# A change to a kernel

A Trainium2 kernel in raw Bass. Each change is traced through the code before it is run; then its result is given, and at the end why.

## The inputs

From the reference program:

~~~python
kernel_name = 'mk_seq_postln_d1_jaxref_r4_2a5f77'
_drawn_inputs = setup_inputs
def setup_inputs(seed: int=0):
    np.random.seed(seed)
    _w = jnp.asarray
    def _L0_attn_setup():
        import jax, jax.numpy as jnp
        import numpy as np
        D_MODEL = 256
        N_HEADS = 16
        KV_HEADS = 4
        D_HEAD = D_MODEL // N_HEADS
        EPS = 1.1920929e-07
        def _rope_factor(n, d_head):
            i = jnp.arange(d_head)
            theta = jnp.power(10000.0, -2.0 * (i // 2).astype(jnp.float32) / d_head)
            pos = jnp.arange(n, dtype=jnp.float32)
            ang = pos[:, None] * theta[None, :]
            cos = jnp.cos(ang)
            sin = jnp.sin(ang) * jnp.where(jnp.arange(n) % 2 == 0, -1.0, 1.0)[:, None]
            return cos + sin
        key = jax.random.key(seed)
        ks = jax.random.split(key, 6)
        b, n = (2, 512)
        s = 1.0 / np.sqrt(D_MODEL)
        return {'x': jax.random.normal(ks[0], (b, n, D_MODEL), dtype=jnp.float32), 'w_q': jax.random.normal(ks[1], (D_MODEL, D_MODEL), dtype=jnp.float32) * s, 'w_k': jax.random.normal(ks[2], (D_MODEL, KV_HEADS * D_HEAD), dtype=jnp.float32) * s, 'w_v': jax.random.normal(ks[3], (D_MODEL, KV_HEADS * D_HEAD), dtype=jnp.float32) * s, 'w_o': jax.random.normal(ks[4], (D_MODEL, D_MODEL), dtype=jnp.float32) * s, 'norm_w': jnp.ones((D_MODEL,), dtype=jnp.float32)}
    _L0_attn_in = _L0_attn_setup()
    def _L0_ffn_setup():
        import jax, jax.numpy as jnp
        import numpy as np
        EPS = 1e-05
        key = jax.random.key(seed)
        kx, kw, kb = jax.random.split(key, 3)
        B, S, K, N = (8, 2048, 256, 256)
        x = jax.random.normal(kx, (B, S, K), dtype=jnp.float32)
        W = jax.random.normal(kw, (N, K), dtype=jnp.float32) * 0.02
        weight_scale = jnp.maximum(jnp.max(jnp.abs(W), axis=1, keepdims=True) / 127.0, EPS)
        weight_int8 = jnp.clip(jnp.round(W / weight_scale), -128, 127).astype(jnp.int8)
        bias = jax.random.normal(kb, (N,), dtype=jnp.float32) * 0.01
        return {'x': x, 'weight_int8': weight_int8, 'weight_scale': weight_scale, 'bias': bias}
    _L0_ffn_in = _L0_ffn_setup()
    _d = {'L0_attn_x': _L0_attn_in['x'], 'L0_attn_w_q': _L0_attn_in['w_q'], 'L0_attn_w_k': _L0_attn_in['w_k'], 'L0_attn_w_v': _L0_attn_in['w_v'], 'L0_attn_w_o': _L0_attn_in['w_o'], 'L0_attn_norm_w': _L0_attn_in['norm_w'], 'L0_ffn_weight_int8': _L0_ffn_in['weight_int8'], 'L0_ffn_weight_scale': _L0_ffn_in['weight_scale'], 'L0_ffn_bias': _L0_ffn_in['bias']}
    _x0 = _d['L0_attn_x']
    _d['L0_attn_x'] = jax.random.normal(jax.random.fold_in(jax.random.key(seed), 1), (8, 1024, 256), dtype=_x0.dtype)
    del _x0
    return _d
def setup_inputs(seed=0):
    import zlib
    import numpy as np
    out = dict(_drawn_inputs(seed))
    spreads = {'L0_attn_norm_w': (1.0, 0.6)}
    factors = {'L0_ffn_bias': 5.845}
    for name, (base, spread) in spreads.items():
        noise = np.random.default_rng([zlib.crc32(name.encode()), seed]).standard_normal(out[name].shape)
        drawn = base * np.exp(spread * noise) if base else spread * noise
        out[name] = jnp.asarray(drawn.astype(out[name].dtype))
    for name, factor in factors.items():
        out[name] = (out[name] * factor).astype(out[name].dtype)
    return out
~~~

## The kernel

This version passes the check below. Parts that the changes do not touch are left out, as marked.

~~~python
P = 128
NB, SEQ, DM = 8, 1024, 256
NH, NKV, DH = 16, 4, 16
TILES = SEQ // P
HALVES = DM // P
UNITS = NH // NKV
CHUNK = 512
NPART = 6
KROWS = NPART * DH
SROWS = KROWS + 3
VW = 32
NEG = -3.0e38
RMS_EPS, LN_EPS, Q_EPS = 1.1920929e-07, 1e-05, 1e-05
MAGIC = 12582912.0
STEPS_OF_UNIT = [(c, kt) for c in range(SEQ // CHUNK) for kt in range(4 * (c + 1))]
UNIT_STEPS = len(STEPS_OF_UNIT)
STEPS = UNITS * UNIT_STEPS
def step_of(n):
    u, s = divmod(n, UNIT_STEPS)
    c, kt = STEPS_OF_UNIT[s]
    q0 = max(0, kt * P - c * CHUNK)
    return u, c, kt, q0, kt >= 4 * c
DIAGS_OF_UNIT = [i for i, (c, kt) in enumerate(STEPS_OF_UNIT) if kt >= 4 * c]
DIAGS = UNITS * len(DIAGS_OF_UNIT)
def diags_before(n):
    u, s = divmod(n, UNIT_STEPS)
    return u * len(DIAGS_OF_UNIT) + sum(d < s for d in DIAGS_OF_UNIT)
# ... lines 28 to 38 left out
MAX_BANKS = max_banks()
NMB = len(MAX_BANKS)
RING = 3
assert UNIT_STEPS * NKV % RING == 0
JRING = 4
SLOTS = NKV
PV_SLOT = 1
OUT_HEAD, JOB_HEAD, SIDE_HEAD = 2, 0, 2
LEADS = [14, 12, 12, 14]
FIRST_LEAD = 10
STEP_ROOM = 384
PE_ROOM = {"xT": 60, "kv": 180, "q": 180, "vT": 60, "out": 60, "sT": 60, "wo": 180}
DVE_ROOM = {"kv": 160, "q": 160, "out": 160, "wo": 400}
MAX_STEP = 8
OUT_STEPS = 2, 6
ST_STEPS = 3, 5, 9, 11
WO_STEPS = 4, 7, 10, 12
XT_STEPS = 13, 15, 16, 17
KV_STEPS = 19, 21
Q_STEPS = 22, 23, 25, 27
VT_STEP = 24
JOBS = {}
def put(step, kind, i, of=0):
    assert step not in JOBS
    JOBS[step] = (kind, i, of)
# ... lines 64 to 80 left out
RESULT_LAG = 6
SUMSQ_STEP = 3
RMS_STEP = 7
SCALE_STEPS = [8, 9, 14, 16]
PART_STEPS = [22, 23, 24, 25, 27, 30]
FIRST_JOBS = [("xT", 0), ("xT", 1), ("xT", 2), ("xT", 3), ("kv", 0), ("kv", 1), ("q", 0), ("q", 1), ("vT", 0),
              ("q", 2), ("q", 3)]
LAST_STEPS = 43, 44, 45, 46
LAST_JOBS = ("sT", 0), ("wo", 0), ("sT", 1), ("wo", 1)
W_LOADS = 6 * HALVES + 1
BUILT, INITS = 3, 2
LN_STEP = 13
NORM_STEP = 18
AMAX_STEP = 21
LAST_MAX = max(JOBS)
assert JOBS[LAST_MAX][0] == "max" and LAST_MAX + 2 < STEPS
NJOB = {"xT": 4, "kv": 2, "q": 4, "vT": 1, "max": UNITS, "out": 2 * UNITS, "sT": 4, "wo": 4}
def banks_at(n, first=False):
    def room(i):
        return CHUNK - step_of(i)[3] + STEP_ROOM + PE_ROOM.get(kind_at(i), 0) - DVE_ROOM.get(kind_at(i - 1), 0)
    def kind_at(i):
        return JOBS[i][0] if i in JOBS else ""
# ... lines 103 to 144 left out
ENTRIES = job_ring()
PLACE = {entry: at for at, entry in enumerate(ENTRIES)}
def attention_ffn(nc, x, w_q, w_k, w_v, w_o, norm_w, w8, wscale, bias, rope, out):
# ... lines 148 to 150 left out
    ALU, ACT, AX = mybir.AluOpType, mybir.ActivationFunctionType, mybir.AxisListType
    F32, BF16, I32 = mybir.dt.float32, mybir.dt.bfloat16, mybir.dt.int32
    with ExitStack() as ctx:
        def sb(name, shape, dt=F32):
            return ctx.enter_context(nc.sbuf_tensor(name, shape, dt))
        def sem(name):
            return ctx.enter_context(nc.semaphore(name))
        rows = sb("rows", [P, NB, TILES, DM])
        w_q_sb = sb("w_q_sb", [P, HALVES, DM])
        w_kv_sb = sb("w_kv_sb", [P, HALVES, P])
        w_o_sb = sb("w_o_sb", [P, HALVES, DM])
        norm_sb = sb("norm_sb", [P, HALVES])
        rope_sb = sb("rope_sb", [P, SEQ])
# ... lines 164 to 175 left out
        inv_rms = sb("inv_rms", [P, TILES])
        junk = sb("junk", [P, 2, DM], BF16)
        xn = sb("xn", [P, 2, 2, DM])
# ... lines 179 to 181 left out
        parts = sb("parts", [P, 2, 3, SEQ], BF16)
        qst = [sb(f"qst{h}", [SROWS, 8, SEQ], BF16) for h in range(HALVES)]
        kst = [sb(f"kst{p}", [SROWS, NKV, SEQ], BF16) for p in range(2)]
# ... lines 185 to 192 left out
        w8_sb = prob[:, 0].bitcast(I32).rearrange("p (h n) w -> p h (n w)", h=HALVES)
# ... lines 194 to 217 left out
        ps_t = ctx.enter_context(nc.psum_tensor("ps_t", [P, RING, CHUNK], F32))
        ps_m = ctx.enter_context(nc.psum_tensor("ps_m", [P, JRING, CHUNK], F32))
        ps_o = ctx.enter_context(nc.psum_tensor("ps_o", [P, CHUNK], F32))
        banks_a = [ps_t[:, 0], ps_t[:, 1], ps_t[:, 2], ps_o[:, :]]
        banks_b = [ps_m[:, g] for g in range(JRING)]
        def ring_bank(kind, b, i):
            return ps_m[:, PLACE[kind, b, i] % JRING]
        def first_bank(n):
            return (banks_a[:3] + banks_b)[n % 7]
        scratch = nc.dram_tensor("scratch", [3, P, 3, SEQ], BF16).ap()
        w_in = sem("w_in")
        x0_in = sem("x0_in")
        x1_in = sem("x1_in")
        x_in = sem("x_in")
        built = sem("built")
        scaled = sem("scaled")
        inited = sem("inited")
        w8T_full = sem("w8T_full")
        w8T_done = sem("w8T_done")
        sumsq_done = sem("sumsq_done")
        rms_done = sem("rms_done")
        xn_done = sem("xn_done")
        full = {k: sem(f"full_{k}") for k in NJOB}
        free = {k: sem(f"free_{k}") for k in NJOB}
        free_v = sem("free_v")
        part1 = sem("part1")
        part2 = sem("part2")
        rest_done = sem("rest_done")
        part3 = sem("part3")
        parts_out = sem("parts_out")
        k_in = sem("k_in")
        q_in = [sem(f"q{u}_in") for u in range(UNITS)]
        first_out = sem("first_out")
        bank_full = sem("bank_full")
        bank_read = sem("bank_read")
        max_done = sem("max_done")
        max_chain = sem("max_chain")
        max_in = sem("max_in")
        scores = sem("scores")
        exped = sem("exped")
# ... lines 258 to 288 left out
        block = ctx.enter_context(nc.Block())
        def every_batch(eng, body):
            for b in range(NB):
                body(b, b % 2, (b - 1) // 2 if b % 2 else b // 2, b == 0, b == NB - 1)
        def wait_apart(eng, semaphore, value):
            if not isinstance(value, int):
                value = eng.to_reg(value)
                eng.wait_ge(w_in, 16)
            eng.wait_ge(semaphore, value)
        def wait_read(eng, kind, i, b):
            eng.wait_ge(free[kind], b * NJOB[kind] + i + 1)
            if kind == "kv":
                eng.wait_ge(free_v, b * NJOB[kind] + i + 1)
        def wait_full(eng, kind, i, b):
            eng.wait_ge(full[kind], b * NJOB[kind] + i + 1)
        @block.sync
        def _(sp):
            sp.dma_start(rows[:, 0], x[0].rearrange("(t p) d -> p t d", p=P)).then_inc(x0_in, 16)
            for h in range(HALVES):
                half = slice(h * P, (h + 1) * P)
                sp.dma_start(w_q_sb[:, h], w_q[half]).then_inc(w_in, 16)
                sp.dma_start(w_kv_sb[:, h, 0:64], w_k[half]).then_inc(w_in, 16)
                sp.dma_start(w_kv_sb[:, h, 64:128], w_v[half]).then_inc(w_in, 16)
                sp.dma_start(w_o_sb[:, h], w_o[half]).then_inc(w_in, 16)
                sp.dma_start(w8_sb[:, h, 0:2 * DM], w8[half].bitcast(I32)).then_inc(w_in, 16)
                sp.dma_start(norm_sb[:, h:h + 1], norm_w[half].rearrange("(p o) -> p o", o=1)).then_inc(w_in, 16)
            sp.dma_start(rope_sb[:, :], rope).then_inc(w_in, 16)
            sp.dma_start(wscale_sb[:, :], wscale.rearrange("n o -> o n").to_broadcast([P, DM])).then_inc(const_in, 16)
            sp.dma_start(bias_sb[:, :], bias.rearrange("(o n) -> o n", o=1).to_broadcast([P, DM])).then_inc(const_in, 16)
            def load_x(batches, landed):
                for b in batches:
                    sp.dma_start(rows[:, b], x[b].rearrange("(t p) d -> p t d", p=P)).then_inc(landed, 16)
            def store_parts(sec, b):
                if b:
                    for landed in ((k_in,), q_in[0:2], q_in[2:4])[sec]:
                        sp.wait_ge(landed, b * 96)
                sp.wait_ge(part3, b * 6 + 2 * sec + 2)
                n = (NKV, 8, 8)[sec] * DH
                sp.dma_start(scratch[sec, 0:n], parts[0:n, sec % 2]).then_inc(parts_out, 16)
            def load_stack(stack, sec, heads, order, b, landed):
                sp.wait_ge(parts_out, b * 48 + 16 * sec + 16)
                for t, part in enumerate(order):
                    src = scratch[sec, heads.start * DH:heads.stop * DH, part].rearrange("(h d) n -> d h n", d=DH)
                    sp.dma_start(stack[t * DH:(t + 1) * DH, heads], src).then_inc(landed, 16)
            Q_ORDER, K_ORDER = (0, 0, 0, 1, 1, 2), (0, 1, 2, 0, 1, 0)
            def load_k(b, par):
                load_stack(kst[par], 0, slice(0, NKV), K_ORDER, b, k_in)
            def load_q(half, b):
                for j, heads in enumerate((slice(0, NKV), slice(NKV, 8))):
                    load_stack(qst[half], 1 + half, heads, Q_ORDER, b, q_in[2 * half + j])
            def load_max(u, b):
                wait_read(sp, "max", u, b)
                h0 = NKV * (u % 2)
                for s in range(3):
                    n = NKV * TILES
                    dst = qst[u // 2][KROWS + s:KROWS + s + 1, h0:h0 + NKV].rearrange("o h (t q) -> o (h t) q", q=P)
                    sp.dma_start(dst, max_rows[n * s:n * (s + 1), :]).then_inc(max_in, 16)
            store_parts(0, 0)
            load_k(0, 0)
            sp.wait_ge(part3, 4)
            for heads, out_ in ((slice(0, NKV), first_out), (slice(NKV, 8), parts_out)):
                at = slice(heads.start * DH, heads.stop * DH)
                sp.dma_start(scratch[1, at], parts[at, 1]).then_inc(out_, 16)
            for heads, out_, value, in_ in ((slice(0, NKV), first_out, 16, q_in[0]), (slice(NKV, 8), parts_out, 32, q_in[1])):
                sp.wait_ge(out_, value)
                for t, part in enumerate(Q_ORDER):
                    src = scratch[1, heads.start * DH:heads.stop * DH, part].rearrange("(h d) n -> d h n", d=DH)
                    sp.dma_start(qst[0][t * DH:(t + 1) * DH, heads], src).then_inc(in_, 16)
            store_parts(2, 0)
            load_x([1], x1_in)
            load_max(0, 0)
            def batch(b, par, prior, first, last):
                if not first:
                    wait_apart(sp, pv_done, b * STEPS)
                load_q(1, b)
                load_max(1, b)
                if first:
                    load_x(range(2, NB // 2), x_in)
                load_max(2, b)
                if first:
                    load_x(range(NB // 2, NB), x_in)
                if not last:
                    store_parts(0, b + 1)
                    load_k(b + 1, 1 - par)
                    store_parts(1, b + 1)
                    wait_apart(sp, pv_done, b * STEPS + 2 * UNIT_STEPS)
                    load_q(0, b + 1)
                load_max(3, b)
                if not last:
                    store_parts(2, b + 1)
                    load_max(0, b + 1)
            every_batch(sp, batch)
            def store_half(g, half):
                sp.wait_ge(o_done, g * 8 + 4 * half + (2 if g == NB - 1 and half else 4))
                if g == NB - 1 and half:
                    sp.wait_ge(o_last, 2)
                tiles = slice(4 * half, 4 * half + 4)
                sp.dma_start(out[g].rearrange("(t p) d -> p t d", p=P)[:, tiles], z[g % 4][:, tiles]).then_inc(z_free[g % 4], 16)
            for g in range(NB):
                store_half(g, 0)
                store_half(g, 1)
            for r in range(4):
                sp.wait_ge(z_free[r], NB // 4 * 32)
        @block.tensor
        def _(pe):
# ... lines 394 to 401 left out
            def job(kind, i, b, par, before, bank_, tail=False):
                if kind == "vT":
                    wait_apart(pe, free["kv"], b * 2 + 2)
                    pe.wait_ge(free_v, b * 2 + 2)
                if before:
                    wait_read(pe, *before)
                if kind == "xT":
                    pe.wait_ge(xn_done, b * 4 + i + 1)
                    for h in range(HALVES):
                        for t in range(2):
                            last = pe.transpose(bank_[:, (2 * h + t) * P:(2 * h + t + 1) * P],
                                                xn[:, i % 2, t, h * P:(h + 1) * P], ident[:, :])
                elif kind == "kv":
                    wait_read(pe, "xT", 3, b)
                    for h in range(HALVES):
                        last = pe.matmul(bank_, w_kv_sb[:, h], xnT[:, h, i * CHUNK:(i + 1) * CHUNK],
                                         start=h == 0, stop=h == HALVES - 1)
                elif kind == "q":
                    half, c = divmod(i, 2)
                    for h in range(HALVES):
                        last = pe.matmul(bank_, w_q_sb[:, h, half * P:(half + 1) * P],
                                         xnT[:, h, c * CHUNK:(c + 1) * CHUNK], start=h == 0, stop=h == HALVES - 1)
                elif kind == "vT":
                    for t in range(TILES):
                        last = pe.transpose(bank_[:, t * 64:(t + 1) * 64], qkv[64:128, 0, t * P:(t + 1) * P],
                                            ident[64:128, 64:128])
                elif kind == "max":
                    pe.wait_ge(max_chain, (b * UNITS + i) * 4 + 4)
                    last = pe.transpose(bank_.bitcast(BF16)[0:3 * NKV * TILES, 0:P],
                                        max_parts[:, :, :].rearrange("p s n -> p (s n)"), ident_bf[:, :])
                elif kind == "out":
                    pe.wait_ge(o_read, b * 8 + i + 1)
                    for t in range(4):
                        last = pe.transpose(bank_[:, t * P:(t + 1) * P], o_sb[:, t * P:(t + 1) * P], ident[:, :])
                elif kind == "sT":
                    wait_read(pe, "out", 6 if isinstance(b, int) and b == NB - 1 and i < 2 else 7, b)
                    for h in range(HALVES):
                        for t in range(2):
                            last = pe.transpose(bank_[:, (2 * h + t) * P:(2 * h + t + 1) * P],
                                                s_sb[:, 2 * i + t, h * P:(h + 1) * P], ident[:, :])
                elif kind == "wo":
                    wait_read(pe, "sT", i, b)
                    for t in range(2):
                        for h in range(HALVES):
                            last = pe.matmul(bank_[:, t * DM:(t + 1) * DM], (xnT[:, h, i * 2 * P:] if tail else sT[:, h])[:, t * P:(t + 1) * P],
                                             w_o_sb[:, h], start=h == 0, stop=h == HALVES - 1)
                last.then_inc(full[kind], 1)
            def bank(b, par, i):
                u, k = divmod(i, NMB)
                qt, heads, k0, length, _ = MAX_BANKS[k]
                if i % NMB == 0:
                    if u == 0:
                        pe.wait_ge(k_in, b * 96 + 96)
                    pe.wait_ge(q_in[u], b * 96 + 96)
                ring = ring_bank("bank", b, i)
                wait_place("bank", b, i)
                for n, j in enumerate(heads):
                    last = pe.matmul(ring[:, n * length:(n + 1) * length],
                                     qst[u // 2][0:KROWS, NKV * (u % 2) + j, qt * P:(qt + 1) * P],
                                     kst[par][0:KROWS, j, k0:k0 + length], start=True, stop=True)
                last.then_inc(bank_full, 1)
# ... lines 463 to 483 left out
                        wait_read(pe, "vT", 0, b)
                for j in range(NKV):
                    last = pe.matmul(ps_o[VW * j:VW * (j + 1), q0:CHUNK], vst[par][:, kt, j], prob[:, n % 3, j, q0:CHUNK],
                                     start=kt == 0, stop=kt == 4 * c + 3)
                last.then_inc(pv_done, 1)
            pe.wait_ge(built, 2)
            pe.wait_ge(scaled, 4)
            for n, (kind, i) in enumerate(FIRST_JOBS):
                job(kind, i, 0, 0, (*FIRST_JOBS[n - 7], 0) if n >= 7 else None, first_bank(n))
            pe.wait_ge(built, BUILT)
            for h in range(HALVES):
                for g in range(HALVES):
                    last = pe.transpose(ps_o[:, :].bitcast(BF16)[:, (2 * h + g) * P:(2 * h + g + 1) * P],
                                        w8_bf[:, g, h * P:(h + 1) * P], ident_bf[:, :])
            last.then_inc(w8T_full, 1)
            before = ("q", 3, 0)
            wait_read(pe, *before)
            pe.wait_ge(inited, INITS)
            for i in range(NMB + FIRST_LEAD):
                bank(0, 0, i)
                if i == NMB + 3:
                    wait_place("max", 0, 0)
                    job("max", 0, 0, 0, None, ring_bank("max", 0, 0))
            for head in range(NKV):
                scores_t(0, 0, 0, head)
            def batch(b, par, prior, first, last):
                jobs = jobs_of(b, first, last)
                for n in range(STEPS):
                    for slot in range(SLOTS):
                        if n + 1 < STEPS:
                            scores_t(b, par, n + 1, slot)
                        elif not last:
                            scores_t(b + 1, 1 - par, 0, slot)
                        if slot == PV_SLOT:
                            if n:
                                times_v(b, par, n - 1)
                            elif not first:
                                times_v(b - 1, 1 - par, STEPS - 1)
                        for i in banks_at(n, first)[slot]:
                            if i < UNITS * NMB:
                                bank(b, par, i)
                            elif not last:
                                bank(b + 1, 1 - par, i - UNITS * NMB)
                    if n in jobs:
                        kind, i, of, other = jobs[n]
                        wait_place(kind, of, i)
                        job(kind, i, of, par ^ other, None, ring_bank(kind, of, i))
# ... lines 531 to 567 left out
        @block.scalar
        def _(act):
            def sumsq_pair(i, b, second):
                if second:
                    pass
                elif isinstance(b, int) and b == 0:
                    act.wait_ge(x0_in, 16)
                else:
                    if isinstance(b, int) and b == 1:
                        act.wait_ge(x1_in, 16)
                    else:
                        act.wait_ge(x_in, 16 * (NB - 2))
                    if i == 0:
                        act.wait_ge(rms_done, b)
                t = 2 * i + second
                if t >= 2 or not (isinstance(b, int) and b == 0):
                    act.wait_ge(sumsq_done, b * 8 + t - 1)
                act.activation(junk[:, t % 2], rows[:, b, t], ACT.Square, accum_out=sumsq[:, t:t + 1]).then_inc(sumsq_done, 1)
            def job(kind, i, b, par, bank_, tail=False):
                if kind not in ("xT", "kv", "vT", "max", "sT"):
                    return
                wait_full(act, kind, i, b)
                later = not (isinstance(b, int) and b == 0)
                if kind == "xT":
                    if later and i == 0:
                        wait_full(act, "q", 3, b - 1)
                    act.activation(xnT[:, :, 2 * i * P:2 * (i + 1) * P], bank_.rearrange("p (h n) -> p h n", h=HALVES),
                                   ACT.Copy).then_inc(free["xT"], 1)
                elif kind == "kv":
                    if later and i == 0:
                        act.wait_ge(rest_done, b * 6)
                        wait_full(act, "vT", 0, b - 1)
                    act.activation(qkv[64:128, 0, i * CHUNK:(i + 1) * CHUNK], bank_[64:128], ACT.Copy).then_inc(free_v, 1)
                elif kind == "vT":
                    act.activation(vst[par][:, :, :, 0:DH], bank_.rearrange("p (t j d) -> p t j d", t=TILES, d=DH),
                                   ACT.Copy).then_inc(free["vT"], 1)
                elif kind == "max":
                    if not (isinstance(b, int) and b == 0 and i == 0):
                        act.wait_ge(max_in, (b * UNITS + i) * 48)
                    act.activation(max_rows[:, :], bank_.bitcast(BF16)[0:3 * NKV * TILES, 0:P], ACT.Copy).then_inc(free["max"], 1)
                elif kind == "sT":
                    if not tail and not (isinstance(b, int) and b == 0 and i == 0):
                        act.wait_ge(full["wo"], b * 4 + i)
                    act.activation(xnT[:, :, i * 2 * P:(i + 1) * 2 * P] if tail else sT[:, :, :], bank_.rearrange("p (h n) -> p h n", h=HALVES),
                                   ACT.Copy).then_inc(free["sT"], 1)
            def first_part(h, b):
                sec, c = divmod(h, 2)
                if sec == 0:
                    act.wait_ge(free["kv"], b * 2 + c + 1)
                    act.wait_ge(free_v, b * 2 + c + 1)
                else:
                    act.wait_ge(free["q"], b * 4 + h - 1)
                if c == 0 and (sec == 2 or not (isinstance(b, int) and b == 0)):
                    act.wait_ge(parts_out, b * 48 + (0, -16, 16)[sec])
                cols = slice(c * CHUNK, (c + 1) * CHUNK)
                act.activation(parts[:, sec % 2, 0, cols], qkv[:, sec % 2, cols], ACT.Copy).then_inc(part1, 1)
            def second_part(h, b):
                sec, c = divmod(h, 2)
                act.wait_ge(rest_done, b * 6 + h + 1)
                cols = slice(c * CHUNK, (c + 1) * CHUNK)
                act.activation(parts[:, sec % 2, 1, cols], rest[:, cols], ACT.Copy).then_inc(part2, 1)
            def exp(b, n, head):
                u, c, kt, q0, _ = step_of(n)
# ... lines 631 to 634 left out
                act.activation(prob[:, n % 3, head, q0:CHUNK], ps_t[:, i % RING, q0:CHUNK], ACT.Exp,
                               scale=DH ** -0.5).then_inc(exped, 1)
            def read_output(b, i):
                u, c = divmod(i, 2)
                act.wait_ge(pv_done, b * STEPS + u * UNIT_STEPS + (4, UNIT_STEPS)[c])
                if not (isinstance(b, int) and b == 0 and i == 0):
                    act.wait_ge(full["out"], b * 8 + i)
                act.activation(o_sb[:, :], ps_o[:, :], ACT.Copy).then_inc(o_read, 1)
            def normalise(b, t, half=0):
                if t % 4 == 0:
                    act.wait_ge(ln_chain, b * 3 + 3 * half + 3)
                act.activation(rows[:, b, t], resid[:, t], ACT.Identity, scale=rstd[:, t:t + 1],
                               bias=shift[:, t:t + 1]).then_inc(y_done, 1)
            for i in range(4):
                sumsq_pair(i, 0, False)
                sumsq_pair(i, 0, True)
            def split_section(sec):
                for part in (first_part, second_part):
                    for h in (2 * sec, 2 * sec + 1):
                        part(h, 0)
            for n, (kind, i) in enumerate(FIRST_JOBS):
                job(kind, i, 0, 0, first_bank(n))
                if (kind, i) == ("kv", 1):
                    split_section(0)
                if (kind, i) == ("q", 1):
                    split_section(1)
            split_section(2)
            act.wait_ge(w8T_full, 1)
            act.activation(w8T[:, :, :], ps_o[:, :].bitcast(BF16)[:, 0:4 * P].rearrange("p (h n) -> p h n", h=HALVES),
                           ACT.Copy).then_inc(w8T_done, 1)
            job("max", 0, 0, 0, ring_bank("max", 0, 0))
            def batch(b, par, prior, first, last):
                jobs = jobs_of(b, first, last)
                for n in range(STEPS):
                    u, s = divmod(n, UNIT_STEPS)
                    for head in range(NKV):
                        exp(b, n, head)
                        if head == OUT_HEAD:
                            if s == 5:
                                read_output(b, 2 * u)
                            if s == 1 and u:
                                read_output(b, 2 * u - 1)
                            if n == 1 and not first:
                                read_output(b - 1, 7)
                        if head == JOB_HEAD and n - 2 in jobs:
                            kind, i, of, other = jobs[n - 2]
                            job(kind, i, of, par ^ other, ring_bank(kind, of, i))
                        if not last and head in (SIDE_HEAD, 3) and 0 <= n - SUMSQ_STEP < 4:
                            sumsq_pair(n - SUMSQ_STEP, b + 1, head == 3)
                        if not last and head == SIDE_HEAD and n - 1 in PART_STEPS:
                            second_part(PART_STEPS.index(n - 1), b + 1)
                        if not last and head == 3 and n in PART_STEPS:
                            first_part(PART_STEPS.index(n), b + 1)
                        if not first and head in (SIDE_HEAD, 3) and 0 <= n - NORM_STEP < 4:
                            normalise(b - 1, 2 * (n - NORM_STEP) + (head == 3))
# ... lines 690 to 736 left out
        def _(dve):
            def job(kind, i, b, par, bank_):
                if kind not in ("kv", "q", "out", "wo"):
                    return
                wait_full(dve, kind, i, b)
                if kind == "kv":
                    if i == 0 and not (isinstance(b, int) and b == 0):
                        dve.wait_ge(rest_done, b * 6)
                    cols = slice(i * CHUNK, (i + 1) * CHUNK)
                    dve.tensor_tensor(qkv[0:64, 0, cols], bank_[0:64], rope_sb[0:64, cols], ALU.mult).then_inc(free["kv"], 1)
                elif kind == "q":
                    half, c = divmod(i, 2)
                    cols = slice(c * CHUNK, (c + 1) * CHUNK)
                    if i == 2:
                        dve.wait_ge(rest_done, b * 6 + 2)
                        wait_full(dve, "vT", 0, b)
                    dve.tensor_tensor(qkv[:, 1 - half, cols], bank_, rope_sb[:, cols], ALU.mult).then_inc(free["q"], 1)
                elif kind == "out":
                    u, c = divmod(i, 2)
                    o = bank_.rearrange("p (t j w) -> p t j w", t=4, w=VW)
                    if b or i:
                        dve.wait_ge(free["out"], b * 8 + i)
                    dve.reciprocal(denom_inv[:, :, :], o[:, :, :, DH]).then_inc(denom, 1)
                    dve.wait_ge(denom, b * 8 + i + 1)
                    dst = s_sb[:, 4 * c:4 * c + 4, 4 * DH * u:4 * DH * (u + 1)].rearrange("p t (j d) -> p t j d", d=DH)
                    dve.tensor_tensor(dst, o[:, :, :, 0:DH], denom_inv[:, :, :].unsqueeze(3).broadcast_to([P, 4, NKV, DH]),
                                      ALU.mult).then_inc(free["out"], 1)
                elif kind == "wo":
                    if i == 0 and not (isinstance(b, int) and b == 0):
                        dve.wait_ge(y_done, b * 8)
                    dve.scalar_tensor_tensor(out=resid[:, 2 * i:2 * i + 2], in0=rows[:, b, 2 * i:2 * i + 2], scalar=2.0,
                                             in1=bank_.rearrange("p (t n) -> p t n", t=2), op0=ALU.mult,
                                             op1=ALU.add).then_inc(free["wo"], 1)
                    wait_read(dve, "wo", i, b)
                    for t in (2 * i, 2 * i + 1):
                        last = dve.bn_stats(stats[:, t], resid[:, t])
                    last.then_inc(stats_done, 1)
                    if i == 0 and not (isinstance(b, int) and b == 0):
                        wait_apart(dve, ln_chain, b * 3)
                    wait_apart(dve, stats_done, b * 4 + i + 1)
                    for t in (2 * i, 2 * i + 1):
                        last = dve.bn_aggr(mean_var[:, t], stats[:, t])
                    last.then_inc(mv_done, 1)
            def bank(b, i):
                u, k = divmod(i, NMB)
                qt, heads, k0, length, diag = MAX_BANKS[k]
                wait_apart(dve, bank_full, b * UNITS * NMB + i + 1)
                if k == 0 and not (isinstance(b, int) and b == 0 and i == 0):
                    wait_apart(dve, max_done, b * UNITS + u)
                n = len(heads)
                view = ring_bank("bank", b, i)[:, 0:n * length].rearrange("p (j k) -> p j k", j=n)
                table = maxes[:, :, :].rearrange("p (j t) s -> p j t s", j=NKV)[:, heads[0]:heads[0] + n, qt]
                if diag:
                    if i >= 2 or b:
                        dve.wait_ge(bank_read, b * UNITS * NMB + i - 1)
                    for m in range(n):
                        last = dve.tensor_tensor_reduce(masked[:, i % 2, m * length:(m + 1) * length], view[:, m, :],
                                                        causal[:, CHUNK - length:CHUNK], 1.0, NEG, ALU.add, ALU.max,
                                                        table[:, m, 1:2])
                else:
                    last = dve.tensor_reduce(table[:, :, 0:1], view, AX.X, ALU.max)
                last.then_inc(bank_read, 1)
                if k == NMB - 1:
                    dve.wait_ge(bank_read, b * UNITS * NMB + i + 1)
                    if not (isinstance(b, int) and b == 0 and u == 0):
                        dve.wait_ge(max_chain, (b * UNITS + u) * 4)
                    dve.tensor_reduce(minus_max[:, :], maxes[:, :, :], AX.X, ALU.max, negate=True).then_inc(max_done, 1)
# ... lines 804 to 815 left out
            def remainder(h, b):
# ... lines 817 to 819 left out
                if h >= 2 or not (isinstance(b, int) and b == 0):
                    dve.wait_ge(part3, b * 6 + h - 1)
                dve.tensor_tensor(rest[:, cols], qkv[:, sec % 2, cols], parts[:, sec % 2, 0, cols], ALU.subtract).then_inc(rest_done, 1)
            def third_part(h, b):
                sec, c = divmod(h, 2)
                cols = slice(c * CHUNK, (c + 1) * CHUNK)
                dve.wait_ge(part2, b * 6 + h + 1)
                dve.tensor_tensor(parts[:, sec % 2, 2, cols], rest[:, cols], parts[:, sec % 2, 1, cols], ALU.subtract).then_inc(part3, 1)
            dve.wait_ge(w_in, W_LOADS * 16)
            for h in range(HALVES):
                for w in (w_q_sb, w_kv_sb):
                    dve.tensor_scalar(w[:, h], w[:, h], norm_sb[:, h:h + 1], None, ALU.mult).then_inc(scaled, 1)
            for p in range(2):
                dve.memset(vst[p][:, :, :, DH:VW], 0.0)
                dve.memset(kst[p][KROWS:SROWS, :, :], 1.0)
            dve.memset(maxes[:, :, :], NEG)
            dve.memset(magic_sb[:, :], MAGIC)
            dve.memset(minus_magic[:, :], -MAGIC)
            dve.memset(amax[:, :], 0.0).then_inc(inited, 1)
            dve.wait_ge(inited, 1)
            for p in range(2):
                last = dve.memset(vst[p][:, :, :, DH:DH + 1], 1.0)
            last.then_inc(inited, 1)
            for n, (kind, i) in enumerate(FIRST_JOBS):
                job(kind, i, 0, 0, first_bank(n))
                if (kind, i) in (("kv", 1), ("q", 1), ("q", 3)):
                    h = 2 * (("kv", 1), ("q", 1), ("q", 3)).index((kind, i))
                    remainder(h, 0)
                    remainder(h + 1, 0)
                    third_part(h, 0)
# ... lines 850 to 852 left out
            def batch(b, par, prior, first, last):
                jobs = jobs_of(b, first, last)
                for n in range(STEPS):
                    if n - 1 in jobs:
                        kind, i, of, other = jobs[n - 1]
                        job(kind, i, of, par ^ other, ring_bank(kind, of, i))
                    for slot in range(SLOTS):
                        for i in banks_at(n, first)[slot]:
                            if i < UNITS * NMB:
                                bank(b, i)
                            elif not last:
                                bank(b + 1, i - UNITS * NMB)
                    if not first and 0 <= n - AMAX_STEP < 4:
                        row_amax(n - AMAX_STEP, b - 1)
# ... lines 867 to 926 left out
        def _(pool):
# ... lines 928 to 937 left out
            def rms(b):
                wait_apart(pool, sumsq_done, b * 8 + 8)
                pool.tensor_scalar(meansq[:, :], sumsq[:, :], 1.0 / DM, RMS_EPS, ALU.mult, ALU.add).then_inc(rms_chain, 1)
                pool.wait_ge(rms_chain, b + 1)
                pool.tensor_tensor(inv_rms[:, :], meansq[:, :], minus_half[:, :], ALU.pow).then_inc(rms_done, 1)
            def scale_rows(i, b):
                if i == 0:
                    pool.wait_ge(rms_done, b + 1)
                if i >= 2 or not (isinstance(b, int) and b == 0):
                    pool.wait_ge(full["xT"], b * 4 + i - 1)
                t = slice(2 * i, 2 * i + 2)
                pool.tensor_tensor(xn[:, i % 2], rows[:, b, t], inv_rms[:, t].unsqueeze(2).broadcast_to([P, 2, DM]),
                                   ALU.mult).then_inc(xn_done, 1)
# ... lines 951 to 962 left out
            def split_max(b, u):
                n = b * UNITS + u
                if not (isinstance(b, int) and b == 0 and u == 0):
                    wait_apart(pool, full["max"], n)
                wait_apart(pool, max_done, n + 1)
                pool.tensor_copy(max_parts[:, 0], minus_max[:, :]).then_inc(max_chain, 1)
                pool.wait_ge(max_chain, n * 4 + 1)
                pool.tensor_tensor(max_rest[:, :], minus_max[:, :], max_parts[:, 0], ALU.subtract).then_inc(max_chain, 1)
                wait_apart(pool, max_chain, n * 4 + 2)
                pool.tensor_copy(max_parts[:, 1], max_rest[:, :]).then_inc(max_chain, 1)
                pool.wait_ge(max_chain, n * 4 + 3)
                pool.tensor_tensor(max_parts[:, 2], max_rest[:, :], max_parts[:, 1], ALU.subtract).then_inc(max_chain, 1)
            def layer_norm(mv, out_rstd, out_shift, chain, done, value, ready, n, parts_done, tiles=slice(0, TILES)):
                wait_apart(pool, done, value)
                pool.tensor_scalar(var_eps[:, tiles], mv[:, tiles, 1], LN_EPS, None, ALU.add).then_inc(chain, 1)
                pool.wait_ge(chain, n * 3 + 1)
                for sem_, value in ready:
                    pool.wait_ge(sem_, value)
                pool.tensor_tensor(out_rstd[:, tiles], var_eps[:, tiles], minus_half[:, tiles], ALU.pow).then_inc(chain, 1)
                pool.wait_ge(chain, n * 3 + 2)
                pool.tensor_tensor(minus_mean[:, tiles], mv[:, tiles, 0], out_rstd[:, tiles], ALU.mult).then_inc(ln_part, 1)
                wait_apart(pool, ln_part, parts_done)
                pool.tensor_scalar(out_shift[:, tiles], minus_mean[:, tiles], -1.0, 0.0, ALU.mult, ALU.add).then_inc(chain, 1)
            def first_norm(b):
                layer_norm(mean_var, rstd, shift, ln_chain, mv_done, b * 4 + 4,
                           () if isinstance(b, int) and b == 0 else ((y_done, b * 8),), b, b + 1)
            def mask(b, n):
                u, c, kt, q0, _ = step_of(n)
                wait_apart(pool, exped, (b * STEPS + n + 1) * NKV)
                block_ = prob[:, n % 3, :, q0:q0 + P]
                pool.affine_select(out=block_, in_=block_, compare_op=ALU.is_ge, fill=0.0, base=0,
                                   pattern=[[0, NKV], [1, P]], channel_multiplier=-1).then_inc(maskd, 1)
            rms(0)
            for i in range(4):
                scale_rows(i, 0)
            pool.wait_ge(w_in, W_LOADS * 16)
            pool.tensor_copy(w8_bf[:, :, :], w8_sb[:, :, 0:2 * DM].rearrange("p h (n w) -> p h n w", w=2)[:, :, :, 0]).then_inc(built, 1)
            split_max(0, 0)
            def batch(b, par, prior, first, last):
                for n in range(STEPS):
                    u, s = divmod(n, UNIT_STEPS)
                    if step_of(n)[4]:
                        mask(b, n)
                    if s == MAX_STEP:
                        if u < UNITS - 1:
                            split_max(b, u + 1)
                        elif not last:
                            split_max(b + 1, 0)
                    if not last:
                        if n == RMS_STEP:
                            rms(b + 1)
                        if n in SCALE_STEPS:
                            scale_rows(SCALE_STEPS.index(n), b + 1)
                        if n in PART_STEPS:
                            remainder(PART_STEPS.index(n), b + 1)
                        if n - 1 in PART_STEPS:
                            third_part(PART_STEPS.index(n - 1), b + 1)
                    if not first and n == LN_STEP + 1:
                        first_norm(b - 1)
            every_batch(pool, batch)
            b = NB - 1
            def add_bias(g, i):
                pool.tensor_tensor(y_bias[:, i].rearrange("p (t n) -> p t n", t=2), rows[:, g, 2 * i:2 * i + 2],
                                   bias_sb[:, :].unsqueeze(1).broadcast_to([P, 2, DM]), ALU.add).then_inc(biased, 1)
            for half in range(2):
                layer_norm(mean_var, rstd, shift, ln_chain, mv_done, b * 4 + 2 * half + 2, ((y_done, b * 8),), b + half,
# ... lines 1029 to 1045 left out
            def second_norm(g):
                layer_norm(z_mean_var[g % 2], z_rstd[g % 2], z_shift[g % 2], fln_chain, z_mv, g * 4 + 4,
                           ((o_done, (g - 1) * 8),) if g >= 2 else (), g, NB + g + 2)
            every_batch(pool, ffn)
_INS = ["L0_attn_x", "L0_attn_w_q", "L0_attn_w_k", "L0_attn_w_v", "L0_attn_w_o", "L0_attn_norm_w",
        "L0_ffn_weight_int8", "L0_ffn_weight_scale", "L0_ffn_bias"]
def rope_table():
# ... lines 1053 to 1056 left out
    return np.ascontiguousarray(np.tile((np.cos(ang) + np.sin(ang) * sign).T, (P // DH, 1)).astype(np.float32))
def kernel(**inputs):
# ... lines 1059 to 1066 left out
        if a.dtype.kind in "iu":
            laid_out[name] = a.astype(_np.int64)
    laid_out["rope"] = rope_table()
    for name, a in laid_out.items():
        arrays[f"in_{name}_dram"] = a
        args.append(nc.dram_tensor(f"in_{name}_dram", a.shape, _mybir.dt.from_np(a.dtype), kind="ExternalInput").ap())
    args.append(nc.dram_tensor("out_0_dram", (NB, SEQ, DM), _mybir.dt.float32, kind="ExternalOutput").ap())
# ... lines 1074 to 1077 left out
~~~

## The check

Each version is built for the chip and then run in the instruction-level simulator with its race detector on. The run must end, and the outputs must be finite and agree with the reference within bounds. A version can fail by a data race, a semaphore race, a deadlock, NaN or inf, wrong values, a read of memory that it has not written, or a refusal by the build. The simulator fills memory that was never written with NaN and refuses most reads of bytes that still belong to an earlier tile.

## Change 1, to the kernel above

~~~diff
--- before.py
+++ after.py
@@ -87,7 +87,7 @@
               ("q", 2), ("q", 3)]
 LAST_STEPS = 43, 44, 45, 46
 LAST_JOBS = ("sT", 0), ("wo", 0), ("sT", 1), ("wo", 1)
-W_LOADS = 6 * HALVES + 1
+W_LOADS = 4 * HALVES
 BUILT, INITS = 3, 2
 LN_STEP = 13
 NORM_STEP = 18
@@ -226,7 +226,10 @@
             return (banks_a[:3] + banks_b)[n % 7]
         scratch = nc.dram_tensor("scratch", [3, P, 3, SEQ], BF16).ap()
         w_in = sem("w_in")
-        x0_in = sem("x0_in")
+        x0_in = [sem(f"x0_in{p}") for p in range(2)]
+        rope_in = sem("rope_in")
+        wo_in = sem("wo_in")
+        w8_in = sem("w8_in")
         x1_in = sem("x1_in")
         x_in = sem("x_in")
         built = sem("built")
@@ -237,6 +240,7 @@
         sumsq_done = sem("sumsq_done")
         rms_done = sem("rms_done")
         xn_done = sem("xn_done")
+        xn_odd = sem("xn_odd")
         full = {k: sem(f"full_{k}") for k in NJOB}
         free = {k: sem(f"free_{k}") for k in NJOB}
         free_v = sem("free_v")
@@ -303,16 +307,14 @@
             eng.wait_ge(full[kind], b * NJOB[kind] + i + 1)
         @block.sync
         def _(sp):
-            sp.dma_start(rows[:, 0], x[0].rearrange("(t p) d -> p t d", p=P)).then_inc(x0_in, 16)
+            for p in range(2):
+                t = slice(4 * p, 4 * p + 4)
+                sp.dma_start(rows[:, 0, t], x[0].rearrange("(t p) d -> p t d", p=P)[:, t]).then_inc(x0_in[p], 16)
+            sp.dma_start(rope_sb[:, :], rope).then_inc(rope_in, 16)
             for h in range(HALVES):
                 half = slice(h * P, (h + 1) * P)
-                sp.dma_start(w_q_sb[:, h], w_q[half]).then_inc(w_in, 16)
-                sp.dma_start(w_kv_sb[:, h, 0:64], w_k[half]).then_inc(w_in, 16)
-                sp.dma_start(w_kv_sb[:, h, 64:128], w_v[half]).then_inc(w_in, 16)
-                sp.dma_start(w_o_sb[:, h], w_o[half]).then_inc(w_in, 16)
-                sp.dma_start(w8_sb[:, h, 0:2 * DM], w8[half].bitcast(I32)).then_inc(w_in, 16)
-                sp.dma_start(norm_sb[:, h:h + 1], norm_w[half].rearrange("(p o) -> p o", o=1)).then_inc(w_in, 16)
-            sp.dma_start(rope_sb[:, :], rope).then_inc(w_in, 16)
+                sp.dma_start(w8_sb[:, h, 0:2 * DM], w8[half].bitcast(I32)).then_inc(w8_in, 16)
+                sp.dma_start(w_o_sb[:, h], w_o[half]).then_inc(wo_in, 16)
             sp.dma_start(wscale_sb[:, :], wscale.rearrange("n o -> o n").to_broadcast([P, DM])).then_inc(const_in, 16)
             sp.dma_start(bias_sb[:, :], bias.rearrange("(o n) -> o n", o=1).to_broadcast([P, DM])).then_inc(const_in, 16)
             def load_x(batches, landed):
@@ -344,7 +346,6 @@
                     dst = qst[u // 2][KROWS + s:KROWS + s + 1, h0:h0 + NKV].rearrange("o h (t q) -> o (h t) q", q=P)
                     sp.dma_start(dst, max_rows[n * s:n * (s + 1), :]).then_inc(max_in, 16)
             store_parts(0, 0)
-            load_k(0, 0)
             sp.wait_ge(part3, 4)
             for heads, out_ in ((slice(0, NKV), first_out), (slice(NKV, 8), parts_out)):
                 at = slice(heads.start * DH, heads.stop * DH)
@@ -406,7 +407,10 @@
                 if before:
                     wait_read(pe, *before)
                 if kind == "xT":
-                    pe.wait_ge(xn_done, b * 4 + i + 1)
+                    if b:
+                        pe.wait_ge(xn_done, b * 4 + i - 1)
+                    else:
+                        pe.wait_ge((xn_done, xn_odd)[i % 2], i // 2 + 1)
                     for h in range(HALVES):
                         for t in range(2):
                             last = pe.transpose(bank_[:, (2 * h + t) * P:(2 * h + t + 1) * P],
@@ -487,8 +491,9 @@
                                      start=kt == 0, stop=kt == 4 * c + 3)
                 last.then_inc(pv_done, 1)
             pe.wait_ge(built, 2)
-            pe.wait_ge(scaled, 4)
             for n, (kind, i) in enumerate(FIRST_JOBS):
+                if (kind, i) == ("kv", 0):
+                    pe.wait_ge(scaled, 4)
                 job(kind, i, 0, 0, (*FIRST_JOBS[n - 7], 0) if n >= 7 else None, first_bank(n))
             pe.wait_ge(built, BUILT)
             for h in range(HALVES):
@@ -499,6 +504,7 @@
             before = ("q", 3, 0)
             wait_read(pe, *before)
             pe.wait_ge(inited, INITS)
+            pe.wait_ge(wo_in, 32)
             for i in range(NMB + FIRST_LEAD):
                 bank(0, 0, i)
                 if i == NMB + 3:
@@ -571,7 +577,7 @@
                 if second:
                     pass
                 elif isinstance(b, int) and b == 0:
-                    act.wait_ge(x0_in, 16)
+                    act.wait_ge(x0_in[i // 2], 16)
                 else:
                     if isinstance(b, int) and b == 1:
                         act.wait_ge(x1_in, 16)
@@ -645,6 +651,12 @@
                     act.wait_ge(ln_chain, b * 3 + 3 * half + 3)
                 act.activation(rows[:, b, t], resid[:, t], ACT.Identity, scale=rstd[:, t:t + 1],
                                bias=shift[:, t:t + 1]).then_inc(y_done, 1)
+            for h in range(HALVES):
+                half = slice(h * P, (h + 1) * P)
+                act.dma_start(w_q_sb[:, h], w_q[half]).then_inc(w_in, 16)
+                act.dma_start(w_kv_sb[:, h, 0:64], w_k[half]).then_inc(w_in, 16)
+                act.dma_start(w_kv_sb[:, h, 64:128], w_v[half]).then_inc(w_in, 16)
+                act.dma_start(norm_sb[:, h:h + 1], norm_w[half].rearrange("(p o) -> p o", o=1)).then_inc(w_in, 16)
             for i in range(4):
                 sumsq_pair(i, 0, False)
                 sumsq_pair(i, 0, True)
@@ -658,6 +670,10 @@
                     split_section(0)
                 if (kind, i) == ("q", 1):
                     split_section(1)
+            act.wait_ge(parts_out, 16)
+            for t, part in enumerate((0, 1, 2, 0, 1, 0)):
+                keys = scratch[0, 0:NKV * DH, part].rearrange("(h d) n -> d h n", d=DH)
+                act.dma_start(kst[0][t * DH:(t + 1) * DH, 0:NKV], keys).then_inc(k_in, 16)
             split_section(2)
             act.wait_ge(w8T_full, 1)
             act.activation(w8T[:, :, :], ps_o[:, :].bitcast(BF16)[:, 0:4 * P].rearrange("p (h n) -> p h n", h=HALVES),
@@ -825,10 +841,6 @@
                 cols = slice(c * CHUNK, (c + 1) * CHUNK)
                 dve.wait_ge(part2, b * 6 + h + 1)
                 dve.tensor_tensor(parts[:, sec % 2, 2, cols], rest[:, cols], parts[:, sec % 2, 1, cols], ALU.subtract).then_inc(part3, 1)
-            dve.wait_ge(w_in, W_LOADS * 16)
-            for h in range(HALVES):
-                for w in (w_q_sb, w_kv_sb):
-                    dve.tensor_scalar(w[:, h], w[:, h], norm_sb[:, h:h + 1], None, ALU.mult).then_inc(scaled, 1)
             for p in range(2):
                 dve.memset(vst[p][:, :, :, DH:VW], 0.0)
                 dve.memset(kst[p][KROWS:SROWS, :, :], 1.0)
@@ -840,6 +852,18 @@
             for p in range(2):
                 last = dve.memset(vst[p][:, :, :, DH:DH + 1], 1.0)
             last.then_inc(inited, 1)
+            dve.wait_ge(w_in, W_LOADS * 16)
+            for h in range(HALVES):
+                for w in (w_q_sb, w_kv_sb):
+                    dve.tensor_scalar(w[:, h], w[:, h], norm_sb[:, h:h + 1], None, ALU.mult).then_inc(scaled, 1)
+            for i in (1, 3):
+                dve.wait_ge(rms_done, 1)
+                if i == 3:
+                    dve.wait_ge(full["xT"], 2)
+                t = slice(2 * i, 2 * i + 2)
+                dve.tensor_tensor(xn[:, 1], rows[:, 0, t], inv_rms[:, t].unsqueeze(2).broadcast_to([P, 2, DM]),
+                                  ALU.mult).then_inc(xn_odd, 1)
+            dve.wait_ge(rope_in, 16)
             for n, (kind, i) in enumerate(FIRST_JOBS):
                 job(kind, i, 0, 0, first_bank(n))
                 if (kind, i) in (("kv", 1), ("q", 1), ("q", 3)):
@@ -993,9 +1017,9 @@
                 pool.affine_select(out=block_, in_=block_, compare_op=ALU.is_ge, fill=0.0, base=0,
                                    pattern=[[0, NKV], [1, P]], channel_multiplier=-1).then_inc(maskd, 1)
             rms(0)
-            for i in range(4):
-                scale_rows(i, 0)
-            pool.wait_ge(w_in, W_LOADS * 16)
+            scale_rows(0, 0)
+            scale_rows(2, 0)
+            pool.wait_ge(w8_in, 32)
             pool.tensor_copy(w8_bf[:, :, :], w8_sb[:, :, 0:2 * DM].rearrange("p h (n w) -> p h n w", w=2)[:, :, :, 0]).then_inc(built, 1)
             split_max(0, 0)
             def batch(b, par, prior, first, last):
~~~

### Trace

1. The hunks in order.
- `W_LOADS` goes from 13 to 8.
- `x0_in` becomes a pair; `rope_in`, `wo_in`, `w8_in` and `xn_odd` are new semaphores.
- Sync: the x load of batch 0 splits into tiles 0-3 and 4-7; rope, w8 and w_o get their own semaphores; the w_q, w_k, w_v and norm loads leave this queue.
- Sync: `load_k(0, 0)` goes.
- PE: xT waits on `xn_done` or `xn_odd`; the `scaled` wait moves to before kv 0; `wo_in` 32 is awaited before the first banks.
- ACT: `sumsq_pair` waits on `x0_in[i // 2]`; eight weight loads are issued here; six copies into `kst[0]` are issued after `split_section(1)`, behind `parts_out` 16.
- DVE: weight scaling moves after the memsets; DVE writes `xn[:, 1]` for i = 1 and 3; it waits on `rope_in`.
- Pool: only `scale_rows(0, 0)` and `scale_rows(2, 0)` remain; the w8 copy waits on `w8_in` 32.

2. Weight counts. ACT issues, for h = 0 and 1, w_q, w_k, w_v and norm: 8 loads, so `w_in` ends at 128 = `W_LOADS * 16`. DVE waits for all of it before scaling. `w8_in` gets 2 x 16 and Pool waits 32; `wo_in` gets 2 x 16 and PE waits 32 before any `wo` job; `rope_in` gets 16 and DVE waits 16 before its first kv job. Each wait needs the full total, so no partial mix meets it. `wait_apart` waits on `w_in` only for non-int values, and `every_batch` passes ints.

3. x loads. Tile t = 2i + second. Pairs 0 and 1 read tiles 0-3 behind `x0_in[0]`; pairs 2 and 3 read tiles 4-7 behind `x0_in[1]`. One load feeds each semaphore. DVE has no direct x0 wait, but `rms_done` 1 follows Pool's `sumsq_done` 8, and the activations counted there followed both loads. `rows` and `inv_rms` are therefore written before the DVE reads.

4. Does the alternating xn scheme hang or overwrite? Pool writes slot 0 for i = 0 (`xn_done` 1). PE xT 0 waits `xn_done` 1 and raises `full["xT"]` to 1. Pool's i = 2 waits `full["xT"]` 1, then gives `xn_done` 2. DVE's i = 1 needs `rms_done` 1 and gives `xn_odd` 1; PE xT 1 takes it, making full 2. DVE's i = 3 waits full 2 and gives `xn_odd` 2; xT 3 takes it. PE xT 2 waits `xn_done` 2 = 2 // 2 + 1. No cycle: the `scaled` wait now stands at kv 0, and DVE raises `scaled` to 4 before its xn work.

5. Later batches. Batch 0 contributes 2 to `xn_done`, each later one 4. Batch 1, i = 0 needs 3, and the line gives 1*4 + 0 - 1 = 3. Batch 4, i = 2 needs 2 + 12 + 3 = 17, and gives 16 + 2 - 1 = 17. Batch 7, i = 3 needs 30, and gives 28 + 3 - 1 = 30. Pool's first slot 1 write in batch 1 waits `full["xT"]` 4, which follows xT 3 and thus DVE's last write.

6. Can `rms(1)` overwrite `inv_rms` under DVE's reads? It waits `sumsq_done` 16. ACT raises that in the batch loop, after its first xT jobs waited `full["xT"]` 4, which follows `xn_odd` 2. Ordered.

7. Operands. The DVE multiply reads `rows` and a broadcast of `inv_rms`, both fp32 SBUF from partition 0, so the start quadrants agree, as the Trainium skill asks on its VectorE page. The DMAs issued from ACT are plain copies without a cast, which HWDGE allows. `w8_sb` aliases `prob[:, 0]`; ACT's route to exp passes `w8T_full` 1, behind PE's `built` 3 wait, which includes Pool's w8 copy.

8. `kst[0]`. DVE's memset covers rows 96-98; the six copies cover rows 0-95. They raise `k_in` by 96, the value PE awaits before bank 0. Sync's `store_parts(0, 1)` waits `k_in` 96 before overwriting `scratch[0]`. That side is sound. What remains is whether `parts_out` 16 proves the store of section 0 has landed.

9. Increments on `parts_out` in the preamble. Before: sync ran `store_parts(0, 0)` (+16), then `load_k(0, 0)` with `sp.wait_ge(parts_out, b * 48 + 16 * sec + 16)`, that is 16. Only afterwards could it issue the heads 4-7 store of section 1 (+16, same semaphore). The removed call carried that wait.
After: sync issues the section 0 store once `part3` is 2, passes `sp.wait_ge(part3, 4)`, then issues the `first_out` store and `sp.dma_start(scratch[1, at], parts[at, 1]).then_inc(parts_out, 16)`. Nothing on sync asks for the first store to finish.

10. Does another engine supply the order through `part3` 4? That value comes from third parts of section 1, after `part2`, after ACT's first parts of section 1. `first_part` waits on `parts_out` only under `if c == 0 and (sec == 2 or ...)` for batch 0, so section 1 does not wait. The `second_part` and `third_part` lines shown wait on `rest_done` and `part2`. ACT's own new wait comes after `split_section(1)`, and nothing shown on DVE waits for it before `part3` 4. Part of DVE's `remainder` and the lines after its preamble `third_part` are left out; no printed line supplies the missing order.

11. So two stores can be in flight on `parts_out` while ACT executes `act.wait_ge(parts_out, 16)`. The DMA page of the Trainium skill says a semaphore shared by two DMAs in flight can reach its threshold through the later one's early engine increments, and that completion is not FIFO per issuing engine. The section 1 half has 4 x 16 = 64 partitions, as has section 0's `n` = 64. The wait for 16 can be met by the second store, or a mix, while `scratch[0]` is incomplete.
ACT would then copy stale keys into `kst[0]`. The same ambiguity touches `first_part(4, 0)`, whose wait is also 16 and guards its overwrite of `parts[:, 0]`. Sync's own wait for 32 is the sum of both and stays sound.

12. Weighing. Counts, xn handoff, weight arrival and key completion all close. The open place is `parts_out` 16, whose meaning depended on the wait inside the removed `load_k(0, 0)`. Overlap is possible on every schedule because no dependency excludes it, although the earlier store will usually land first and values may well come out right. A data race on `scratch[0]` follows from the same hole, but its root is one wait that two unordered increments can satisfy. The forecast is a semaphore race on `parts_out`.

Verdict before the run: it fails with a semaphore race (chance of passing: 17 in 100).

### Result

The version failed with a semaphore race.

~~~text
SemaphoreRace: SP (I-65) increments semaphore 138:parts_out from 16 to 32 and is not ordered after Activation (I-10533)'s wait for it >= 16, which can be met by SP (I-62) (incremented it to 16) and also by this update: on hardware the wait may pass after either.
~~~

## Trying a fix

Steps 9 and 11 found this: semaphore 138:`parts_out` goes to 16 by SP (I-62) and from 16 to 32 by SP (I-65), leaving Activation (I-10533)'s wait ambiguous. Sync needs its removed wait for 16 back, which also protects `first_part(4, 0)`.

~~~diff
--- before.py
+++ after.py
@@ -347,4 +347,5 @@
                     sp.dma_start(dst, max_rows[n * s:n * (s + 1), :]).then_inc(max_in, 16)
             store_parts(0, 0)
+            sp.wait_ge(parts_out, 16)
             sp.wait_ge(part3, 4)
             for heads, out_ in ((slice(0, NKV), first_out), (slice(NKV, 8), parts_out)):
~~~

Sync now issues the heads 4-7 store only after the section 0 store has landed, so both ACT waits for 16 have one meaning. No count changes, and the awaited store is already issued, so no cycle arises. The wait for 32 precedes section 2's store, and `k_in` is awaited at 96 before sync adds to it. The remaining risk is a fault that the early stop hid, in the xn handoff or left-out lines. Chance of passing: 88 in 100.

The patched version passed the check.

The run confirms that restoring sync's wait clears the race and that no fault hid behind it in simulation; the patched version was not run on a chip. It cures the fault, since both ACT waits for 16 now count one store. It gives up the overlap of the section 0 store with both section 1 stores, though the `first_out` store needed no such order. The key copies stay on ACT.

## Why change 1 failed

The deciding rule is that of a wait for at least a count: an increment that the wait did not count is safe when ordered after the wait, or after the increments that the wait counted. Before the change, sync's wait inside `load_k(0, 0)` gave the second kind of order.

A chip could be harmed: per the DMA page of the Trainium skill, the threshold can fill early, so ACT could copy an incomplete `scratch[0]` into `kst[0]`, or overwrite `parts` under the store.

The trace in hindsight. The forecast before the run was right. Step 9 decided it by asking what wait left with `load_k(0, 0)`; step 10 tested whether `part3` 4 replaced it, and step 11 named both ACT waits for 16. The recounts hold: `xn_done` 3, 17 and 30, `w_in` 128, and 64 partitions in each store. Step 10 rests partly on left-out lines of `remainder` and of the DVE preamble; the message settles that they supply no order. Step 7's use of `built` 3 also leans on left-out increments, and the patched version supports it in simulation only. Step 11 goes too far where it lets the second store alone meet 16 while `scratch[0]` is incomplete: both stores spread over all 16 engines, and an engine's increment lands only after its earlier writes, so on a chip only a mix of the two stores' increments does that. Step 12's "will usually land first" is a guess that no run shows.

To carry over. When a load is moved off a queue, list the waits inside the removed call and check whether one of them kept two DMA increments of a shared semaphore apart, since a wait for the lower count on another engine depends on it, unless the later increment is ordered after that wait, or after the increments that the wait counted, in another way.
